# A change to a kernel

A Trainium2 kernel in raw Bass. Each change is traced through the code before it is run; then its result is given, and at the end why.

## The inputs

The reference program's inputs, by name, type and shape:

~~~text
L0_attn_x: float32 [16, 256, 128]
L0_attn_gamma: float32 [1, 1, 128]
L0_attn_beta: float32 [1, 1, 128]
L0_attn_w_qkv: float32 [128, 384]
L0_attn_w_out: float32 [128, 128]
L0_attn_b_out: float32 [128]
L0_ffn_gate_w: float32 [8, 128]
L0_ffn_w1: float32 [8, 128, 128]
L0_ffn_w2: float32 [8, 128, 128]
L0_ffn_w3: float32 [8, 128, 128]
L0_ffn_sw1: float32 [128, 128]
L0_ffn_sw2: float32 [128, 128]
L0_ffn_sw3: float32 [128, 128]
L0_ffn_expert_bias: float32 [8]
L1_attn_Wq: float32 [128, 1024]
L1_attn_Wk: float32 [128, 1024]
L1_attn_Wv: float32 [128, 1024]
L1_attn_Wo: float32 [1024, 128]
L1_attn_Kq: float32 [16, 64, 64]
L1_attn_Kk: float32 [16, 64, 64]
L1_ffn_Wqkv: float32 [6, 128, 3072]
L1_ffn_q_scale: float32 [6, 64]
L1_ffn_k_scale: float32 [6, 64]
L1_ffn_Wo: float32 [6, 1024, 128]
L1_ffn_ln_g: float32 [6, 128]
L1_ffn_ln_b: float32 [6, 128]
L1_ffn_W1: float32 [6, 128, 682]
L1_ffn_b1: float32 [6, 682]
L1_ffn_W2: float32 [6, 341, 128]
L1_ffn_b2: float32 [6, 128]
~~~

## The kernel

This version passes the check below. Parts that the changes do not touch are left out, as marked.

~~~python
from contextlib import ExitStack
import numpy as np
import concourse.bass as bass
from concourse import mybir
F32 = mybir.dt.float32
F32R = mybir.dt.float32r
BF16 = mybir.dt.bfloat16
I32 = mybir.dt.int32
ACT = mybir.ActivationFunctionType
ALU = mybir.AluOpType
AX = mybir.AxisListType
P = 128
D = 128
NBLK = 32
NSEQ = 16
SEQ = 256
H = 16
HD = 64
INNER = H * HD
PAIRS = H // 2
DEPTH = 6
WIN = 32
FH = 341
FT = [(0, 128), (128, 128), (256, 85)]
# ... lines 25 to 31 stand in the diff
def norm_stats(nc, ctx, X, tag, residual=None):
    def sb(name, shape):
        return ctx.enter_context(nc.sbuf_tensor(name + tag, shape, F32))
    mean = sb("mean", [P, NBLK])
    rstd = sb("rstd", [P, NBLK])
    with ExitStack() as inner:
        def sem(name):
            return inner.enter_context(nc.semaphore(name + tag))
        st = inner.enter_context(nc.sbuf_tensor("lst" + tag, [P, NBLK, 6], F32))
        mv = inner.enter_context(nc.sbuf_tensor("lmv" + tag, [P, NBLK, 2], F32))
# ... lines 42 to 48 stand in the diff
        powered = sem("powered")
        block = inner.enter_context(nc.Block())
        parts = [slice(0, NBLK // 2), slice(NBLK // 2, NBLK)]
        @block.vector
        def _(dve):
            dve.memset(half[:], -0.5).then_inc(half_set, 1)
            if residual is not None:
                for part in parts:
                    dve.tensor_tensor(X[:, part], X[:, part], residual[:, part], ALU.add).then_inc(with_residual, 1)
            for a, part in enumerate(parts):
                if residual is not None:
                    dve.wait_ge(with_residual, a + 1)
# ... lines 61 to 68 left out
                dve.tensor_scalar(ve[:, part], mv[:, part, 1], EPS_LN, None, ALU.add).then_inc(kept, 1)
# ... lines 70 to 78 left out
def norm_stage(nc, X, tag, residual=None, keep=None):
    with ExitStack() as ctx:
        mean, rstd = norm_stats(nc, ctx, X, tag, residual)
        applied = ctx.enter_context(nc.semaphore("applied" + tag))
# ... lines 83 to 95 left out
def linear_stage(nc, X, c, w):
    with ExitStack() as ctx:
        def sb(name, shape, dt=F32):
            return ctx.enter_context(nc.sbuf_tensor(name, shape, dt))
        counters = []
        def sem(name):
            counters.append(ctx.enter_context(nc.semaphore(name)))
            return counters[-1]
        def psum(name):
            return ctx.enter_context(nc.psum_tensor(name, [P, 512], F32))
# ... lines 106 to 124 left out
        oT = sb("a_oT", [P, GS, SEQ])
# ... lines 126 to 129 left out
        loaded = ctx.enter_context(nc.semaphore("a_loaded"))
        normed = sem("a_normed")
# ... lines 132 to 150 left out
        def _(sp):
# ... lines 152 to 157 left out
            sp.dma_start(bout[:], w["b_out"].rearrange("(o d) -> o d", o=1).to_broadcast([P, D])).then_inc(loaded, 16)
# ... lines 159 to 161 left out
        def _(pe):
            pe.wait_ge(loaded, LOADED)
            with pe.Fori(0, NSEQ // GS) as g:
                for u in range(GS):
                    pe.wait_ge(normed, count(2 * GS * g + 2 * u + 2))
# ... lines 167 to 224 left out
        def _(act):
            act.wait_ge(loaded, LOADED)
            with act.Fori(0, NSEQ // GS) as g:
# ... lines 228 to 231 left out
                for u in range(GS):
# ... lines 233 to 235 left out
                    act.activation(q[:, u], K[u % 2][:, SEQ:2 * SEQ], ACT.Copy).then_inc(q_drained, 1)
                for u in range(GS):
                    act.wait_ge(turn_full, count(2 * GS * g + GS + u + 1))
                    act.activation(ket[:, u], A[u % 2][:, 0:SEQ], ACT.Copy).then_inc(turn_drained, 1)
                for u in range(GS):
                    act.wait_ge(o_full, count(GS * g + u + 1))
                    act.activation(oT[:, u], R[u % 2][:, 0:SEQ], ACT.Copy).then_inc(o_drained, 1)
        @block.vector
        def _(dve):
            dve.wait_ge(loaded, LOADED)
            with dve.Fori(0, NSEQ // GS) as g:
                dve.wait_ge(turn_full, count(2 * GS * g))
                for u in range(2 * GS):
                    b = 2 * GS * g + u
                    dve.tensor_scalar(xn[:, u], X[:, bass.ds(b, 1), :].rearrange("p o d -> p (o d)"),
                                      mean[:, bass.ds(b, 1)], rstd[:, bass.ds(b, 1)],
                                      ALU.subtract, ALU.mult).then_inc(normed, 1)
# ... lines 253 to 269 left out
                for u in range(GS):
                    dve.wait_ge(y_full, count(GS * g + u + 1))
                    x = X[:, bass.ds(2 * GS * g + 2 * u, 2), :]
                    dve.scalar_tensor_tensor(out=x, in0=x, scalar=2.0,
                                             in1=R[u % 2][:, 0:SEQ].rearrange("p (k d) -> p k d", k=2),
                                             op0=ALU.mult, op1=ALU.add).then_inc(y_summed, 1)
                    dve.wait_ge(y_summed, count(GS * g + u + 1))
                    dve.tensor_tensor(x, x, bout[:, None, :].to_broadcast([P, 2, D]), ALU.add).then_inc(y_added, 1)
                dve.wait_ge(y_added, count(GS * g + GS))
def expert_stage(nc, X, c, w):
    NE = 8
    with ExitStack() as ctx:
        def sb(name, shape, dt=F32):
            return ctx.enter_context(nc.sbuf_tensor(name, shape, dt))
        counters = []
        def sem(name):
            counters.append(ctx.enter_context(nc.semaphore(name)))
            return counters[-1]
        def psum(name):
            return ctx.enter_context(nc.psum_tensor(name, [P, 512], F32))
# ... lines 290 to 301 left out
        first = sb("e_first", [P, NBLK])
# ... lines 303 to 315 left out
        loaded = ctx.enter_context(nc.semaphore("e_loaded"))
# ... lines 317 to 330 left out
        mixed = sem("e_mixed")
# ... lines 332 to 356 left out
        def _(pe):
# ... lines 358 to 371 left out
            with pe.Fori(0, NI) as i:
                turn_x(NI + i)
                for s in range(UN + 4):
# ... lines 375 to 389 left out
                    if s >= 4:
# ... lines 391 to 399 left out
                        pe.matmul(ob[k % 2][:, 0:P], ggT[:, r % 2], w2[:, e], start=(e == 0),
                                  stop=(e == NE)).then_inc(mixed, 1)
        @block.scalar
        def _(act):
            def take_x(i):
                act.wait_ge(x_turned, count(i + 1))
                act.activation(xT[:].rearrange("p k t -> p (k t)"), xb[:], ACT.Copy).then_inc(x_ready, 1)
# ... lines 407 to 414 left out
            with act.Fori(0, NI) as i:
                take_x(NI + i)
                act.wait_ge(coeffs, count(2 * i + 2))
                for s in range(UN + 3):
# ... lines 419 to 424 left out
                    if s >= 3:
# ... lines 426 to 428 left out
                        if r >= 2:
                            act.wait_ge(mixed, count(u - 1))
# ... lines 431 to 497 left out
def feature_stage(nc, X, c, w):
    with ExitStack() as ctx:
        def sb(name, shape, dt=F32):
            return ctx.enter_context(nc.sbuf_tensor(name, shape, dt))
        counters = []
        def sem(name):
            counters.append(ctx.enter_context(nc.semaphore(name)))
            return counters[-1]
        def psum(name, n=512):
            return ctx.enter_context(nc.psum_tensor(name, [P, n], F32))
# ... lines 508 to 520 left out
        V = sb("g_V", [P, 2, 2, H, HD + 1])
        qT = sb("g_qT", [P, 2, H, SEQ])
        kT = sb("g_kT", [P, 2, H, SEQ])
        at = sb("g_at", [P, 2, 3 * P])
        zs = sb("g_zs", [P, 2, 4])
        zr = sb("g_zr", [P, 2, 4])
        on = sb("g_on", [P, 2, H, HD])
        oT = sb("g_oT", [P, PAIRS, SEQ])
# ... lines 529 to 531 left out
        acc = [psum("g_acc0"), psum("g_acc1")]
# ... lines 533 to 540 left out
        proj_drained = sem("g_proj_drained")
# ... lines 542 to 552 left out
        mixed = sem("g_mixed")
        z_kept = sem("g_z_kept")
        z_recip = sem("g_z_recip")
        head_out = sem("g_head_out")
# ... lines 557 to 574 left out
        def _(pe):
# ... lines 576 to 598 left out
            def scores(n, par, h, first):
                N = n * H + h
                if h == 0:
                    pe.wait_ge(turn_kept, count(n * F_TURN + F_TURN))
                    pe.wait_ge(proj_drained, count(n * F_PROJ + F_PROJ))
                if not (first and h < 2):
                    pe.wait_ge(masked, count(N - 1))
# ... lines 606 to 609 left out
            def mix(n, par, h, first=False):
                N = n * H + h
                pe.wait_ge(masked, count(N + 1))
                if h % 2 == 0 and not (first and h < 4):
                    pe.wait_ge(head_out, count(n * PAIRS + h // 2 - 1))
                a, o = at[:, h % 2], (h % 2) * 130
                bank = acc[h // 2 % 2]
                pe.matmul(bank[:, o:o + 65], a[:, 0:P], V[:, par, 0, h], start=True, stop=True)
                pe.matmul(bank[:, o + 65:o + 130], a[:, P:SEQ], V[:, par, 0, h], start=True, stop=False)
                pe.matmul(bank[:, o + 65:o + 130], a[:, SEQ:SEQ + P], V[:, par, 1, h],
                          start=False, stop=True).then_inc(mixed, 1)
            def turn_out(n, q):
                pe.wait_ge(head_out, count(n * PAIRS + 2 * q + 2))
# ... lines 623 to 638 left out
            def heads(n, par, first=False, ahead=2):
                for h in range(H):
                    scores(n, par, h, first)
                    if ahead >= 1:
                        project(n + 1, h)
                    if ahead >= 2:
                        project(n + 2, h - H)
                    if ahead >= 1:
                        turn_features(n + 1, h)
                    if ahead >= 2:
                        turn_features(n + 2, h - H)
                    if h >= F_MIX_LAG:
                        mix(n, par, h - F_MIX_LAG, first)
                    elif not first:
                        mix(n - 1, 1 - par, h + H - F_MIX_LAG)
                    if h in F_OUT_TURN_STEPS:
                        turn_out(n, F_OUT_TURN_STEPS.index(h))
                    if h + H in F_OUT_TURN_STEPS and not first:
                        turn_out(n - 1, F_OUT_TURN_STEPS.index(h + H))
                    if h in F_OUT_STEPS and not first:
                        out_product(n - 1, F_OUT_STEPS.index(h))
# ... lines 660 to 689 left out
        def _(act):
# ... lines 691 to 697 left out
            def project(n, par, step, first=False):
                for slot in [i for i, at_step in enumerate(F_PROJ_STEPS) if at_step == step]:
# ... lines 700 to 711 left out
                    t.then_inc(proj_drained, 1)
# ... lines 713 to 715 left out
            def drain_out(n, q):
# ... lines 717 to 719 left out
                act.activation(oT[:, 2 * q:2 * q + 2], tur[:].rearrange("p (r t) -> p r t", t=SEQ),
                               ACT.Copy).then_inc(oT_ready, 1)
            def heads(n, par, first=False, ahead=2):
                for h in range(H):
                    if ahead >= 1:
                        project(n + 1, 1 - par, h)
                    if ahead >= 2:
                        project(n + 2, par, h - H)
                    if ahead >= 1:
                        exponentials(n + 1, h)
                    if ahead >= 2:
                        exponentials(n + 2, h - H)
                    if h in F_OUT_TURN_STEPS:
                        drain_out(n, F_OUT_TURN_STEPS.index(h))
                    if h + H in F_OUT_TURN_STEPS and not first:
                        drain_out(n - 1, F_OUT_TURN_STEPS.index(h + H))
# ... lines 736 to 753 left out
        def _(dve):
            def maxima(n, unit, first):
                j = n * 4 + unit
                k, part = divmod(unit, 2)
                dve.wait_ge(proj_drained, count(n * F_PROJ + f_slot_qkv(k, part) + 1))
# ... lines 759 to 761 left out
                dve.tensor_reduce(hi[:, part, 0], f, AX.X, ALU.max).then_inc(largest, 1)
            def minima(n, unit, first):
# ... lines 764 to 768 left out
                dve.tensor_reduce(hi[:, part, 1], f, AX.X, ALU.min).then_inc(smallest, 1)
            def sums(n, unit, first):
# ... lines 771 to 775 left out
                dve.tensor_reduce(es[:, part], ex[:, part], AX.X, ALU.add).then_inc(summed, 1)
# ... lines 777 to 793 left out
            def mask(n, h, first):
                N = n * H + h
                dve.wait_ge(scored, count(N + 1))
                if not (first and h < 2):
                    dve.wait_ge(mixed, count(N - 1))
                dve.tensor_tensor(at[:, h % 2], sco[h % 2][:, 0:3 * P], tri[:], ALU.mult).then_inc(masked, 1)
            def drain_pair(n, r, first=False):
                Q = n * PAIRS + r
                dve.wait_ge(mixed, count(n * H + 2 * r + 2))
                a = acc[r % 2][:, 0:260].rearrange("p (h k d) -> p h k d", h=2, k=2)
                z, zi = zs[:, r % 2], zr[:, r % 2]
                dve.tensor_scalar(z.rearrange("p (h k) -> p h k", h=2), a[:, :, :, HD], 1e-12, None,
                                  ALU.add).then_inc(z_kept, 1)
# ... lines 807 to 811 left out
                dve.tensor_tensor(on[:, :, 2 * r:2 * r + 2].rearrange("p k h d -> p h k d"), a[:, :, :, 0:HD],
                                  zi.rearrange("p (h k) -> p h k", h=2)[:, :, :, None].to_broadcast([P, 2, 2, HD]),
                                  ALU.mult).then_inc(head_out, 1)
            def add_attn(n):
                dve.wait_ge(projected, count(n + 1))
                x = X[:, bass.ds(2 * n, 2), :]
                dve.tensor_tensor(x, x, wop[:, 0:SEQ].rearrange("p (k d) -> p k d", k=2), ALU.add).then_inc(added, 1)
            def heads(n, par, first=False, ahead=2):
                for h in range(H):
                    if (h - F_DRAIN_LAG) % 2 == 0:
                        if h >= F_DRAIN_LAG:
                            drain_pair(n, (h - F_DRAIN_LAG) // 2, first)
                        elif not first:
                            drain_pair(n - 1, PAIRS + (h - F_DRAIN_LAG) // 2)
                    if ahead >= 1:
                        softmaxes(n + 1, h)
                    if ahead >= 2:
                        softmaxes(n + 2, h - H)
                    mask(n, h, first)
                    if ahead >= 1:
                        keep_features(n + 1, 1 - par, h)
                    if ahead >= 2:
                        keep_features(n + 2, par, h - H)
                    if h == F_ADD_STEP and not first:
                        add_attn(n - 1)
            dve.memset(V[:].rearrange("p a k h d -> p (a k h) d")[:, :, HD:HD + 1], 1.0).then_inc(ones_set, 1)
            dve.wait_ge(loaded, LOADED)
            for j in range(4):
                dve.wait_ge(folded, count(j + 1))
                part, a = divmod(j, 2)
                to = wf[:, part * INNER:(part + 1) * INNER].rearrange("p (r a f) -> p r a f", a=2, f=HD)
                dve.tensor_copy(to[:, :, a], sco[a][:].rearrange("p (r f) -> p r f", f=HD)).then_inc(fold_kept, 1)
# ... lines 844 to 902 left out
PROJ = 13
TURN = 8
NEWTON = 12
# ... lines 906 to 911 left out
STEPS = 16
# ... lines 913 to 922 left out
ROWS = 16
# ... lines 924 to 926 left out
    step = FIRST_STEP + 3 * (g - 1) + t
    return () if g == 0 else (step,) if step < STEPS - 2 else (step, step + 1)
def deep_stage(nc, X, c, w):
    with ExitStack() as ctx:
        def sb(name, shape, dt=F32):
            return ctx.enter_context(nc.sbuf_tensor(name, shape, dt))
        counters = []
        def sem(name):
            counters.append(ctx.enter_context(nc.semaphore(name)))
            return counters[-1]
# ... lines 937 to 955 left out
        raw = sb("raw", [P, 2, 2, INNER])
        spare = sb("spare", [P, 4 * INNER])
        t2 = spare[:, 0:2 * INNER].rearrange("p (a n) -> p a n", a=2)
        sq = spare[:, 2 * INNER:4 * INNER].rearrange("p (a n) -> p a n", a=2)
        wqkv = spare[:, 0:3 * INNER]
# ... lines 961 to 966 left out
        sesqui = sb("sesqui", [P, 4 * H])
        half = sb("half", [P, 4])
        V = sb("V", [P, 2, 2, INNER])
        qT = sb("qT", [P, 2, PAIRS, SEQ])
        kT = sb("kT", [P, 2, PAIRS, SEQ])
# ... lines 972 to 981 stand in the diff
            return ap if len(shape) == 1 else ap.rearrange("p (a n) -> p a n", a=shape[0])
        mask32 = within(0, 512)
        xs4 = within(0, 4, D)
        xn = within(512, 4, D)
# ... lines 986 to 997 left out
        def psum(name, banks=1):
            shape = [P, 512] if banks == 1 else [P, banks, 512]
            return ctx.enter_context(nc.psum_tensor(name, shape, F32))
        sco = psum("sco", 2)
        acc = [psum("acc0"), psum("acc1")]
# ... lines 1003 to 1006 left out
        gate_ps, up_ps, out_ps = [sco[:, 0], sco[:, 1]], [acc[0][:], acc[1][:]], aux
        trn_ps = back_ps = wop
        def gen_of(slot, single):
            return gen0 if single or slot % 2 == 0 else aux
        const_in = ctx.enter_context(nc.semaphore("const_in"))
# ... lines 1012 to 1017 stand in the diff
        w1_high = sem("w1_high")
        w1_low = sem("w1_low")
        x_high = sem("x_high")
        f_low = sem("f_low")
        tables = sem("tables")
        staged = sem("staged")
        proj_full = sem("proj_full")
        proj_drained = sem("proj_drained")
# ... lines 1026 to 1035 left out
        rotated = sem("rotated")
        scored = sem("scored")
        maxed = sem("maxed")
        lowered = sem("lowered")
        exped = sem("exped")
# ... lines 1041 to 1047 stand in the diff
        attn_added = sem("attn_added")
        f_staged = sem("f_staged")
        f_bias = sem("f_bias")
        f_t1 = sem("f_t1")
        f_shifted = sem("f_shifted")
# ... lines 1053 to 1069 left out
        def _(sp):
# ... lines 1071 to 1074 left out
            def load_attn(l):
                sp.wait_ge(rotated, count(l * NSEQ * 4))
                sp.wait_ge(const_in, 32)
                sp.dma_start(wqkv, w["Wqkv"][bass.ds(l, 1)].rearrange("o d n -> (o d) n")).then_inc(wqkv_in, 16)
                sp.wait_ge(tables, count(l))
                sp.wait_ge(const_in, 32)
                sp.dma_start(qks[:, 0], w["q_scale"][bass.ds(l, 1)].to_broadcast([P, HD])).then_inc(attn_w_in, 16)
                sp.dma_start(qks[:, 1], w["k_scale"][bass.ds(l, 1)].to_broadcast([P, HD])).then_inc(attn_w_in, 16)
                sp.wait_ge(projected, count(l * NSEQ))
                sp.wait_ge(const_in, 32)
                sp.dma_start(wo[:], w["Wo"][bass.ds(l, 1)].rearrange("o (r p) n -> p (o r) n", p=P)).then_inc(attn_w_in, 16)
            def load_ffn(l):
                sp.wait_ge(f_added, count(l * 8))
                sp.wait_ge(const_in, 32)
                sp.dma_start(w1[:], w["W1"][bass.ds(l, 1)].rearrange("o d n -> (o d) n")).then_inc(ffn_w_in, 16)
                sp.dma_start(w2[:, 0:2], w["W2"][bass.ds(l, 1), 0:256].rearrange("o (r p) n -> p (o r) n", p=P)).then_inc(ffn_w_in, 16)
                sp.dma_start(w2[0:85, 2], w["W2"][bass.ds(l, 1), 256:FH].rearrange("o p n -> (o p) n")).then_inc(ffn_w_in, 16)
                sp.dma_start(b1[:], w["b1"][bass.ds(l, 1)].rearrange("o p t -> (o p) t")).then_inc(ffn_w_in, 16)
# ... lines 1093 to 1105 stand in the diff
                pe.matmul(to, a_hi, b_lo, start=True, stop=False)
                pe.matmul(to, a_lo, b_hi, start=False, stop=False)
                return pe.matmul(to, a_hi, b_hi, start=False, stop=True)
            def project(n, step, single=False):
                if step not in PROJ_STEPS:
# ... lines 1111 to 1113 left out
                pe.wait_ge(proj_drained, count(n * PROJ + (slot if single or slot < 2 else slot - 1)))
# ... lines 1115 to 1118 left out
                else:
                    k, part, a = PROJ_ORDER[slot - 1]
                    at = part * INNER + a * 512
                    t = split_product(gen[:], xT_hi[:, k * P:(k + 1) * P], xT_lo[:, k * P:(k + 1) * P],
                                      wqkv_hi[:, at:at + 512], wqkv_lo[:, at:at + 512])
                t.then_inc(proj_full, 1)
            def turn_qk(n, step):
# ... lines 1126 to 1131 left out
                for r in range(4):
                    at = (4 * a + r) * P
                    t = pe.transpose(trn[:, r * P:(r + 1) * P], raw[:, k, part, at:at + P], c["ident"][:])
                t.then_inc(turn_full, 1)
            def scores(n, par, o, j):
                N = 2 * n + o
                if j == 0:
                    pe.wait_ge(turn_kept, count(n * TURN + TURNED_FOR[o]))
                    pe.wait_ge(lowered, count(N))
                    for hp in range(2):
                        pe.matmul(sco[:, hp], identb[:], mask[:], start=True, stop=True)
                r = 4 * o + j
                for k in range(2):
                    for g in range(4):
                        q = k * P + g * WIN
                        back = 0 if q == 0 else WIN
                        at = (2 * j + k) * HD + WIN - back
                        for hp in range(2):
                            lo = 64 * hp
                            t = pe.matmul(sco[g * WIN:g * WIN + WIN, hp, at:at + back + WIN],
                                          qT[lo:lo + 64, par, r, q:q + WIN], kT[lo:lo + 64, par, r, q - back:q + WIN],
# ... lines 1153 to 1177 stand in the diff
                    pe.wait_ge(attn_added, count(n))
                for r in range(PAIRS):
                    t = pe.matmul(wop[:, k * P:(k + 1) * P], oT[:, r, k * P:(k + 1) * P], wo[:, r],
                                  start=(r == 0), stop=(r == PAIRS - 1))
                if k == 1:
                    t.then_inc(projected, 1)
            def attend(n, par, step, first=False):
                if step in range(0, 4):
# ... lines 1186 to 1195 stand in the diff
                for h in range(STEPS):
                    if not first:
                        attend(n - 1, 1 - par, h + STEPS)
                    attend(n, par, h, first)
                    if ahead >= 1:
                        project(n + 1, h)
                    if ahead >= 2:
                        project(n + 2, h - STEPS)
                    if ahead >= 1:
                        turn_qk(n + 1, h)
            def prepare(l, step):
                n = l * NSEQ
                if step == FIRST_STEP:
                    pe.wait_ge(attn_w_in, (l + 1) * ATTN_W)
# ... lines 1210 to 1212 left out
                project(n + 1, step - STEPS, True)
# ... lines 1214 to 1242 left out
            def f_hidden(m, t):
                at, rows = FT[t]
# ... lines 1245 to 1253 left out
                split_product(gate_ps[t % 2][0:rows, :], w1_hi[:, FH + at:FH + at + rows],
                              w1_lo[:, FH + at:FH + at + rows], xnT_hi[:], xnT_lo[:]).then_inc(f_gate, 1)
# ... lines 1256 to 1275 left out
            def layer(l, last):
                attention(l)
                pe.wait_ge(attn_added, count((l + 1) * NSEQ))
                pe.wait_ge(ffn_w_in, (l + 1) * FFN_W)
                pe.wait_ge(w1_high, count(l + 1))
                pe.wait_ge(w1_low, count(l + 1))
                f_in(8 * l)
                f_return(8 * l)
                f_norm(8 * l)
                if last:
                    with pe.Fori(0, 7) as g:
                        feed(l, g, True, False)
                    feed(l, 7, False, False)
                else:
                    for g in range(8):
                        feed(l, g, g < 7, True)
            pe.wait_ge(filled, count(FILLED))
# ... lines 1293 to 1299 left out
        def _(act):
            def project(n, par, step, single=False, first=False):
# ... lines 1302 to 1305 left out
                act.wait_ge(proj_full, count(n * PROJ + slot + 1))
                if slot == 0:
                    act.activation(xT_hi[0:64, 0:SEQ], gen[0:64, 0:SEQ], ACT.Copy)
                    act.activation(xT_hi[64:128, 1:SEQ + 1], gen[64:128, 0:SEQ], ACT.Copy).then_inc(x_high, 1)
                else:
                    k, part, a = PROJ_ORDER[slot - 1]
                    cols = slice(a * 512, a * 512 + 512)
                    if part == 2:
                        act.activation(V[:, par, k, cols], gen[:], ACT.Copy).then_inc(proj_drained, 1)
                    else:
                        act.activation(raw[:, k, part, cols], gen[:], ACT.Copy)
                        if a == 0 and not (first and k == 0):
                            act.wait_ge(reduced, count(n * 4 + 2 * k + part - 1))
                        act.activation(sq[:, part, cols], gen[:], ACT.Square).then_inc(proj_drained, 1)
            def keep_turn(n, par, step):
                if step not in TURN_STEPS:
                    return
                slot = TURN_STEPS.index(step)
                k, part, a = TURN_ORDER[slot]
                act.wait_ge(turn_full, count(n * TURN + slot + 1))
                act.activation((qT, kT)[part][:, par, 4 * a:4 * a + 4, k * P:(k + 1) * P],
                               trn[:].rearrange("p (r t) -> p r t", t=P), ACT.Copy).then_inc(turn_kept, 1)
# ... lines 1328 to 1348 stand in the diff
                cols = slice(piece * INNER, (piece + 1) * INNER)
                t = act.activation(wqkv_hi[:, cols], wqkv[:, cols], ACT.Copy)
                if piece == 2:
                    t.then_inc(wqkv_high, 1)
            def split_w1(l):
                act.wait_ge(ffn_w_in, (l + 1) * FFN_W)
                act.activation(w1_hi[:], w1[:], ACT.Copy).then_inc(w1_high, 1)
            def heads(n, par, first=False, ahead=2, split=None):
                for h in range(STEPS):
                    if not first:
                        attend(n - 1, h + STEPS)
                    attend(n, h)
                    if ahead >= 1:
                        project(n + 1, 1 - par, h)
                    if ahead >= 2:
                        project(n + 2, par, h - STEPS)
                    if ahead >= 1:
                        keep_turn(n + 1, 1 - par, h)
                    if ahead == 0 and split is not None and h in SPLIT_STEPS:
                        split_wqkv(split, SPLIT_STEPS.index(h))
# ... lines 1369 to 1396 left out
            def f_gelus(m, t):
                rows = FT[t][1]
# ... lines 1399 to 1402 left out
                act.activation(gl[0:rows, t % 2], gate_ps[t % 2][0:rows, :], ACT.Gelu,
                               bias=b1[0:rows, 3 + t:4 + t]).then_inc(f_gelu, 1)
# ... lines 1405 to 1415 left out
            def layer(l, last):
                act.preload_act_table(ACT.Exp)
                attention(l, last)
                act.preload_act_table(ACT.Gelu)
                act.wait_ge(attn_added, count((l + 1) * NSEQ))
                act.wait_ge(ffn_w_in, (l + 1) * FFN_W)
                f_shift(8 * l)
                f_affine(8 * l)
                if last:
                    with act.Fori(0, 7) as g:
                        feed(l, g, True, False)
                    feed(l, 7, False, False)
                else:
                    for g in range(8):
                        feed(l, g, g < 7, True)
            act.wait_ge(filled, count(DVE_FILLS))
            act.activation(xT_hi[64:128, 0:1], zero[64:128, 0:1], ACT.Copy)
            act.activation(xT_lo[64:128, 0:1], zero[64:128, 0:1], ACT.Copy).then_inc(filled, 1)
# ... lines 1434 to 1442 left out
        def _(dve):
            def heads_of(ap):
                return ap.rearrange("p (h d) -> p h d", d=HD)
            def reduce_sq(n, k, part):
                j = 2 * k + part
                dve.wait_ge(proj_drained, count(n * PROJ + slot_qkv(k, part) + 1))
                dve.tensor_reduce(ss[:, j * H:(j + 1) * H], heads_of(sq[:, part]), AX.X, ALU.add).then_inc(reduced, 1)
# ... lines 1450 to 1455 left out
            def add_parts(n, k, part):
                j = n * 4 + 2 * k + part
                dve.wait_ge(cos_part, count(j + 1))
                dve.tensor_tensor(raw[:, k, part], raw[:, k, part], t2[:, part], ALU.add).then_inc(summed, 1)
# ... lines 1460 to 1477 left out
                if step == SEED_STEP:
                    seeds(n)
            def highest(n, o):
                N = 2 * n + o
                dve.wait_ge(scored, count(N + 1))
# ... lines 1483 to 1511 stand in the diff
                dve.tensor_tensor(x, x, wop[:, 0:SEQ].rearrange("p (k d) -> p k d", k=2),
                                  ALU.add).then_inc(attn_added, 1)
            def attend(n, step, l, s, first=False):
                if step in (4, 12):
# ... lines 1516 to 1532 stand in the diff
                    if ahead >= 2:
                        project(n + 2, h - STEPS)
            def low_x(n):
                dve.wait_ge(x_high, count(n + 1))
                dve.tensor_tensor(xT_lo[0:64, 0:SEQ], gen0[0:64, 0:SEQ], xT_hi[0:64, 0:SEQ].bitcast(F32), ALU.subtract)
                dve.tensor_tensor(xT_lo[64:128, 1:SEQ + 1], gen0[64:128, 0:SEQ],
                                  xT_hi[64:128, 1:SEQ + 1].bitcast(F32), ALU.subtract).then_inc(proj_drained, 1)
            def make_tables(l):
                dve.wait_ge(attn_w_in, (l + 1) * ATTN_W)
# ... lines 1542 to 1568 left out
            def f_stat(m):
# ... lines 1570 to 1581 left out
                dve.tensor_scalar(ve[:], mv[:, :, 1], EPS_LN, None, ALU.add).then_inc(f_ve, 1)
# ... lines 1583 to 1587 left out
            def f_gated(m, t):
                rows = FT[t][1]
# ... lines 1590 to 1594 left out
                dve.scalar_tensor_tensor(out=hT[0:rows, t], in0=up_ps[t % 2][0:rows, :],
                                         scalar=b1[0:rows, t:t + 1], in1=gl[0:rows, t % 2],
                                         op0=ALU.add, op1=ALU.mult).then_inc(f_h, 1)
            def f_add(m, g):
# ... lines 1599 to 1601 left out
                dve.tensor_tensor(x, x, out_ps[:].rearrange("p (k d) -> p k d", k=4), ALU.add).then_inc(f_added, 1)
# ... lines 1603 to 1619 left out
            def layer(l, last):
                attention(l)
                dve.wait_ge(ffn_w_in, (l + 1) * FFN_W)
                f_stat(8 * l)
                f_normal(8 * l)
                f_low_part(8 * l)
                if last:
                    with dve.Fori(0, 7) as g:
                        feed(l, g, True, False)
                    feed(l, 7, False, False)
                else:
                    for g in range(8):
                        feed(l, g, g < 7, True)
                        if g == 0:
                            make_tables(l + 1)
            dve.memset(half[:], -0.5).then_inc(filled, 1)
            dve.memset(xT4[64:128, :, 0:1], 0.0).then_inc(filled, 1)
# ... lines 1637 to 1643 stand in the diff
            make_tables(0)
            for step in range(FIRST_STEP, STEPS):
                prepare(0, step)
            if DEPTH > 1:
                with dve.Fori(0, DEPTH - 1) as l:
                    layer(l, last=False)
            layer(DEPTH - 1, last=True)
        @block.gpsimd
        def _(pool):
            def sine(n, k, part, first):
                j = n * 4 + 2 * k + part
                pool.wait_ge(proj_drained, count(n * PROJ + slot_qkv(k, part) + 1))
# ... lines 1656 to 1659 left out
                for a in range(2):
                    pool.tensor_tensor(dst[:, :, a], src[:, :, 1 - a],
                                       table[:, part, 1, k, 32 * a:32 * a + 32][:, None, :].to_broadcast([P, H, 32]),
                                       ALU.mult).then_inc(sin_part, 1)
            def inverse(n):
# ... lines 1665 to 1668 left out
                for i in range(3):
                    at = n * NEWTON + 4 * i
                    pool.wait_ge(newton, count(at + 1))
                    pool.tensor_tensor(na[:], rs[:], hx[:], ALU.mult).then_inc(newton, 1)
                    pool.wait_ge(newton, count(at + 2))
                    pool.tensor_tensor(na[:], na[:], rs[:], ALU.mult).then_inc(newton, 1)
                    pool.wait_ge(newton, count(at + 3))
                    pool.tensor_tensor(na[:], sesqui[:], na[:], ALU.subtract).then_inc(newton, 1)
                    pool.wait_ge(newton, count(at + 4))
                    pool.tensor_tensor(rs[:], rs[:], na[:], ALU.mult).then_inc(newton if i < 2 else inv_norm, 1)
            def scale(n, k, part):
# ... lines 1680 to 1683 left out
                at = (2 * k + part) * H
                pool.tensor_tensor(x, x, rs[:, at:at + H][:, :, None].to_broadcast([P, H, HD]),
                                   ALU.mult).then_inc(rotated, 1)
            def stage(l, s):
                if isinstance(s, int):
                    if s > 0:
                        pool.wait_ge(proj_full, count((l * NSEQ + s - 1) * PROJ + 1))
                    pool.tensor_tensor(xs[:], X[:, 2 * s:2 * s + 2], zero[:, None, :].to_broadcast([P, 2, D]),
                                       ALU.add).then_inc(staged, 1)
                else:
                    pool.wait_ge(proj_full, count((l * NSEQ + s - 1) * PROJ + 1))
# ... lines 1695 to 1702 left out
                for j in range(4):
                    if step == SCALE_STEPS[j]:
                        scale(n, j // 2, j % 2)
                if step == STAGE_STEP:
                    stage(l, s)
# ... lines 1708 to 1714 stand in the diff
                    normalise(n, step // 8)
            def heads(l, s, ahead=2):
                for h in range(STEPS):
                    attend(l * NSEQ + s, h)
                    if ahead >= 1:
                        project(l, s + 1, h)
                    if ahead >= 2:
                        project(l, s + 2, h - STEPS)
            def prepare(l, step, first=False):
                project(l, 0, step, first)
                project(l, 1, step - STEPS)
# ... lines 1726 to 1731 left out
            def f_stage(l, g):
# ... lines 1733 to 1735 left out
                if isinstance(g, int):
                    pool.tensor_tensor(xs4, x, zero[:, None, :].to_broadcast([P, 4, D]), ALU.add).then_inc(f_staged, 1)
# ... lines 1738 to 1741 left out
                pool.tensor_tensor(x, x, b2[:, None, :].to_broadcast([P, 4, D]), ALU.add).then_inc(f_bias, 1)
# ... lines 1743 to 1749 left out
            def layer(l, last):
                heads(l, 0)
                with pool.Fori(1, NSEQ - 2) as s:
                    heads(l, s)
                heads(l, NSEQ - 2, ahead=1)
                heads(l, NSEQ - 1, ahead=0)
                if not last:
                    low_wqkv(l + 1)
                low_w1(l)
                pool.wait_ge(attn_added, count((l + 1) * NSEQ))
                pool.wait_ge(ffn_w_in, (l + 1) * FFN_W)
                f_stage(l, 0)
                if last:
                    with pool.Fori(1, 8) as g:
                        f_stage(l, g)
                else:
                    for g in range(1, 8):
                        f_stage(l, g)
                        prepare_beside(l, g - 1)
                    prepare_beside(l, 7)
            pool.wait_ge(filled, count(FILLED))
# ... lines 1771 to 1778 left out
def network(nc, c, w, out):
    with ExitStack() as ctx:
        X = ctx.enter_context(nc.sbuf_tensor("X", [P, NBLK, D], F32))
        ident = ctx.enter_context(nc.sbuf_tensor("ident", [P, P], F32))
        x_in = ctx.enter_context(nc.semaphore("x_in"))
        x_out = ctx.enter_context(nc.semaphore("x_out"))
# ... lines 1785 to 1811 left out
def shape_constants():
# ... lines 1813 to 1817 left out
    base = (half + f(0.4 * HD)) / f(1.4 * HD)
# ... lines 1819 to 1851 left out
        for t, (at, rows) in enumerate(FT):
# ... lines 1853 to 1869 left out
~~~

## The check

Each version is built for the chip and then run in the instruction-level simulator with its race detector on. The run must end, and the outputs must be finite and agree with the reference within bounds. A version can fail by a data race, a semaphore race, a deadlock, NaN or inf, wrong values, a read of memory that it has not written, or a refusal by the build. The simulator fills memory that was never written with NaN and refuses most reads of bytes that still belong to an earlier tile.

## Change 1, to the kernel above

~~~diff
--- before.py
+++ after.py
@@ -25,7 +25,7 @@
 EPS_LN = 1e-5
 NEG = -1.0e30
 MAGIC = float(np.array([0x5EF759DF], np.uint32).view(np.float32)[0])
-DVE_FILLS = 8
+DVE_FILLS = 7
 FILLED = DVE_FILLS + 1
 def count(n):
     return n + 1
@@ -42,7 +42,7 @@
         ve = inner.enter_context(nc.sbuf_tensor("lve" + tag, [P, NBLK], F32))
         half = inner.enter_context(nc.sbuf_tensor("lhalf" + tag, [P, NBLK], F32))
         half_set = sem("half_set")
-        with_residual = sem("with_residual")
+        with_residual = None if residual is None else sem("with_residual")
         stats = sem("stats")
         means = sem("means")
         kept = sem("kept")
@@ -972,10 +972,11 @@
         mx = sb("mx", [P, ROWS])
         den = sb("den", [P, 2, ROWS])
         rden = sb("rden", [P, 2, ROWS])
-        prT = sb("prT", [P, 2, ROWS, P + WIN])
+        Vs = sb("Vs", [P, 2, 2, INNER])
+        E = sb("E", [P, ROWS, HD])
         room = sb("room", [P, 4096])
         oT = room[:, 0:PAIRS * SEQ].rearrange("p (r t) -> p r t", t=SEQ)
-        E = room[:, PAIRS * SEQ:4096].rearrange("p (o s j) -> p o s j", o=2, s=ROWS)
+        T = room[:, PAIRS * SEQ:4096].rearrange("p (o s j) -> p o s j", o=2, s=ROWS)
         def within(start, *shape):
             size = int(np.prod(shape))
             ap = room[:, start:start + size]
@@ -1012,6 +1013,7 @@
         wqkv_in = ctx.enter_context(nc.semaphore("wqkv_in"))
         attn_w_in = ctx.enter_context(nc.semaphore("attn_w_in"))
         ffn_w_in = ctx.enter_context(nc.semaphore("ffn_w_in"))
+        v_moved = [ctx.enter_context(nc.semaphore("v_moved0")), ctx.enter_context(nc.semaphore("v_moved1"))]
         filled = sem("filled")
         wqkv_high = sem("wqkv_high")
         wqkv_low = sem("wqkv_low")
@@ -1041,7 +1043,8 @@
         totalled = sem("totalled")
         recips = sem("recips")
         normed = sem("normed")
-        scattered = sem("scattered")
+        flipped = sem("flipped")
+        half_mixed = sem("half_mixed")
         mixed = sem("mixed")
         head_out = sem("head_out")
         projected = sem("projected")
@@ -1093,13 +1096,23 @@
                 sp.dma_start(lng[:], w["ln_g"][bass.ds(l, 1)].rearrange("o (p i) -> (o p) i", i=1)).then_inc(ffn_w_in, 16)
                 sp.dma_start(lnb[:], w["ln_b"][bass.ds(l, 1)].rearrange("o (p i) -> (o p) i", i=1)).then_inc(ffn_w_in, 16)
                 sp.dma_start(b2[:], w["b2"][bass.ds(l, 1)].to_broadcast([P, D])).then_inc(ffn_w_in, 16)
-            load_attn(0)
-            load_ffn(0)
+            def move_v(n, par):
+                sp.wait_ge(proj_drained, count(n * PROJ + PROJ))
+                sp.dma_start(Vs[WIN:P, par], V[0:P - WIN, par]).then_inc(v_moved[par], 16)
+                sp.dma_start(Vs[0:WIN, par, 1], V[P - WIN:P, par, 0]).then_inc(v_moved[par], 16)
+            def layer(l):
+                load_attn(l)
+                move_v(l * NSEQ, 0)
+                load_ffn(l)
+                move_v(l * NSEQ + 1, 1)
+                with sp.Fori(1, NSEQ // 2) as i:
+                    move_v(l * NSEQ + 2 * i, 0)
+                    move_v(l * NSEQ + 2 * i + 1, 1)
+            layer(0)
             if DEPTH > 1:
                 with sp.Fori(1, DEPTH) as l:
-                    load_attn(l)
-                    load_ffn(l)
-        WQKV, ATTN_W, FFN_W = 16, 48, 112
+                    layer(l)
+        WQKV, ATTN_W, FFN_W, V_MOVES = 16, 48, 112, 32
         @block.tensor
         def _(pe):
             def split_product(to, a_hi, a_lo, b_hi, b_lo):
@@ -1153,25 +1166,31 @@
                                           start=False, stop=True, skip_group_check=True)
                 if j == 3:
                     t.then_inc(scored, 1)
-            def mix(n, par, o, j, first):
+            def mix(n, par, o, late, first):
                 N = 2 * n + o
-                b = j // 2
-                if j == 0:
-                    pe.wait_ge(scattered, count(N + 1))
-                if j % 2 == 0 and not (first and o == 0):
-                    pe.wait_ge(head_out, count(2 * N + b - 1))
-                base = SEQ * (j % 2)
-                for k in range(2):
-                    for hp in range(2):
-                        lo, h, s = 64 * hp, 8 * o + 2 * j + hp, 8 * hp + 2 * j + k
-                        if k == 0:
-                            t = pe.matmul(acc[b][lo:lo + 64, base:base + P + WIN], V[:, par, 0, h * HD:(h + 1) * HD],
-                                          prT[:, o, s, :], start=True, stop=True)
-                        else:
-                            t = pe.matmul(acc[b][lo:lo + 64, base + P:base + SEQ], V[:, par, 1, h * HD:(h + 1) * HD],
-                                          prT[:, o, s, 0:P], start=False, stop=True, skip_group_check=True)
-                if j % 2 == 1:
-                    t.then_inc(mixed, 1)
+                if late == 0:
+                    pe.wait_ge(flipped, count(N + 1))
+                    pe.wait_ge(v_moved[par], (n - par) * (V_MOVES // 2) + V_MOVES)
+                    if not (first and o == 0):
+                        pe.wait_ge(head_out, count(2 * N))
+                else:
+                    pe.wait_ge(half_mixed, count(N + 1))
+                for j in range(4):
+                    for k in range(2):
+                        at = (4 * j + 2 * k + late) * WIN
+                        for back in range(2):
+                            for b in range(2):
+                                g = 2 * late + b
+                                if back and k == 0 and g == 0:
+                                    continue
+                                rows = slice(g * WIN, g * WIN + WIN)
+                                for hp in range(2):
+                                    lo, h, s = 64 * hp, 8 * o + 2 * j + hp, 8 * hp + 2 * j + k
+                                    t = pe.matmul(acc[b][lo:lo + 64, at:at + WIN],
+                                                  (Vs if back else V)[rows, par, k, h * HD:(h + 1) * HD],
+                                                  T[rows, o, s, WIN - WIN * back:2 * WIN - WIN * back],
+                                                  start=back == 0, stop=True, skip_group_check=True)
+                t.then_inc(mixed if late else half_mixed, 1)
             def out_product(n, k):
                 if k == 0:
                     pe.wait_ge(head_out, count(4 * n + 4))
@@ -1186,10 +1205,10 @@
                     scores(n, par, 0, step)
                 if step in range(8, 12):
                     scores(n, par, 1, step - 8)
-                if step in range(12, 16):
-                    mix(n, par, 0, step - 12, first)
-                if step in range(20, 24):
-                    mix(n, par, 1, step - 20, first)
+                if step in (12, 14):
+                    mix(n, par, 0, (step - 12) // 2, first)
+                if step in (20, 22):
+                    mix(n, par, 1, (step - 20) // 2, first)
                 if step in (25, 26):
                     out_product(n, step - 25)
             def heads(n, par, first=False, ahead=2):
@@ -1328,21 +1347,21 @@
             def exps(n, o):
                 N = 2 * n + o
                 act.wait_ge(lowered, count(N + 1))
-                e = E[:, o].rearrange("p s j -> p (s j)")
+                e = E[:].rearrange("p s j -> p (s j)")
                 act.activation(e, e, ACT.Exp).then_inc(exped, 1)
             def drain_mix(n, o, b):
-                act.wait_ge(mixed, count(4 * n + 2 * o + b + 1))
+                act.wait_ge(mixed, count(2 * n + o + 1))
                 if o == 0 and b == 0:
                     act.wait_ge(projected, count(n))
-                r = 4 * o + 2 * b
-                act.activation(oT[:, r:r + 2, :].rearrange("p r t -> p (r t)"), acc[b][:], ACT.Copy).then_inc(head_out, 1)
+                to = oT[:, 4 * o:4 * o + 4, :].rearrange("p r t -> p (r t)").rearrange("p (c b q) -> p c b q", b=2, q=WIN)
+                act.activation(to[:, :, b], acc[b][:].rearrange("p (c q) -> p c q", q=WIN), ACT.Copy).then_inc(head_out, 1)
             def attend(n, step):
                 if step in (5, 13):
                     exps(n, step // 8)
-                if step in (14, 16):
-                    drain_mix(n, 0, (step - 14) // 2)
-                if step in (22, 24):
-                    drain_mix(n, 1, (step - 22) // 2)
+                if step in (15, 16):
+                    drain_mix(n, 0, step - 15)
+                if step in (23, 24):
+                    drain_mix(n, 1, step - 23)
             def split_wqkv(l, piece):
                 if piece == 0:
                     act.wait_ge(wqkv_in, (l + 1) * WQKV)
@@ -1483,29 +1502,21 @@
                 s = sco[:].rearrange("p b (c j) -> p (b c) j", j=HD)
                 dve.tensor_reduce(mx[:], s, AX.X, ALU.max).then_inc(maxed, 1)
                 dve.wait_ge(maxed, count(N + 1))
-                dve.tensor_tensor(E[:, o], s, mx[:][:, :, None].to_broadcast([P, ROWS, HD]),
+                dve.tensor_tensor(E[:], s, mx[:][:, :, None].to_broadcast([P, ROWS, HD]),
                                   ALU.subtract).then_inc(lowered, 1)
             def totals(n, o):
                 N = 2 * n + o
                 dve.wait_ge(exped, count(N + 1))
-                dve.tensor_reduce(den[:, o], E[:, o], AX.X, ALU.add).then_inc(totalled, 1)
+                dve.tensor_reduce(den[:, o], E[:], AX.X, ALU.add).then_inc(totalled, 1)
                 dve.wait_ge(totalled, count(N + 1))
                 dve.reciprocal(rden[:, o], den[:, o]).then_inc(recips, 1)
-            def scatter(n, o, b, first):
+            def flip(n, o, first):
                 N = 2 * n + o
-                if b == 1:
-                    dve.wait_ge(normed, count(N + 1))
-                    if not first:
-                        dve.wait_ge(mixed, count(2 * N - 2))
-                    for g in range(4):
-                        q = slice(g * WIN, g * WIN + WIN)
-                        dve.transpose(prT[q, o, :, q], E[q, o, :, WIN:2 * WIN])
-                else:
-                    for g in range(1, 4):
-                        q, before = slice(g * WIN, g * WIN + WIN), slice(g * WIN - WIN, g * WIN)
-                        dve.transpose(prT[before, o, :, q], E[q, o, :, 0:WIN])
-                    dve.transpose(prT[P - WIN:P, o, 0:ROWS:2, P:P + WIN],
-                                  E[0:WIN, o, 1:ROWS:2, 0:WIN]).then_inc(scattered, 1)
+                dve.wait_ge(normed, count(N + 1))
+                if not first:
+                    dve.wait_ge(mixed, count(N - 1))
+                dve.transpose(T[:, o].rearrange("p s j -> p (s j)"),
+                              E[:].rearrange("p s j -> p (s j)")).then_inc(flipped, 1)
             def add_attn(n, l, s):
                 dve.wait_ge(projected, count(n + 1))
                 x = X[:, bass.ds(2 * s, 2), :]
@@ -1516,17 +1527,15 @@
                     highest(n, step // 8)
                 if step in (6, 14):
                     totals(n, step // 8)
-                if step in (8, 9):
-                    scatter(n, 0, 9 - step, first)
-                if step in (16, 17):
-                    scatter(n, 1, 17 - step, first)
+                if step in (9, 17):
+                    flip(n, step // 16, first)
                 if step == 27:
                     add_attn(n, l, s)
-            def heads(l, s, par, first=False, second=False, ahead=2):
+            def heads(l, s, par, first=False, ahead=2):
                 n = l * NSEQ + s
                 for h in range(STEPS):
                     if not first:
-                        attend(n - 1, h + STEPS, l, s - 1, second)
+                        attend(n - 1, h + STEPS, l, s - 1, first=False)
                     attend(n, h, l, s, first)
                     if ahead >= 1:
                         project(n + 1, h)
@@ -1637,7 +1646,6 @@
             dve.memset(zero[:], 0.0).then_inc(filled, 1)
             dve.memset(sesqui[:], 1.5).then_inc(filled, 1)
             dve.memset(magic[:], MAGIC).then_inc(filled, 1)
-            dve.memset(prT[:], 0.0).then_inc(filled, 1)
             dve.wait_ge(const_in, 32)
             dve.tensor_copy(mask[:], mask32).then_inc(filled, 1)
             dve.tensor_copy(identb[:], c["ident"][:]).then_inc(filled, 1)
@@ -1708,7 +1716,7 @@
             def normalise(n, o):
                 N = 2 * n + o
                 pool.wait_ge(recips, count(N + 1))
-                pool.tensor_tensor(E[:, o], E[:, o], rden[:, o][:, :, None].to_broadcast([P, ROWS, HD]),
+                pool.tensor_tensor(E[:], E[:], rden[:, o][:, :, None].to_broadcast([P, ROWS, HD]),
                                    ALU.mult).then_inc(normed, 1)
             def attend(n, step):
                 if step in (7, 15):
~~~

### Trace

1. Diff in order.
 - `DVE_FILLS` goes 8 to 7, so `FILLED` goes 9 to 8.
 - `with_residual` is created only when a residual exists.
 - `prT` goes; `Vs` [P,2,2,1024] and `E` [P,16,64] arrive; the old `E` range of `room` is named `T`.
 - `v_moved[0..1]` are plain semaphores outside `counters`. `scattered` goes; `flipped` and `half_mixed` arrive.
 - SP gains `move_v` DMAs and a new layer order.
 - PE `mix` is rewritten on `acc[0..1]`, at steps 12, 14, 20, 22.
 - ACT `exps` uses the single `E`; `drain_mix` uses a new layout, at steps 15, 16, 23, 24.
 - DVE: `highest` and `totals` use the single `E`; `flip` replaces `scatter`; `second` is dropped; the `prT` memset goes.
 - Pool `normalise` works on the single `E`.

2. Fills. DVE increments `filled` at `half`, `xT4`, `zero`, `sesqui`, `magic`, `mask`, `identb`: seven. ACT waits `count(DVE_FILLS)` and adds one, so `FILLED` is 8. The count closes.

3. Residual. `with_residual` is incremented and waited only under `residual is not None` in the printed lines. Lines 61 to 68 are untouched and left out.

4. Space. `prT` took 2\*16\*160\*4 = 20480 bytes. `Vs` takes 16384 and `E` takes 4096, again 20480. `T` is 2\*16\*64 = 2048 elements, exactly `room[2048:4096]`. No growth.

5. Are all bytes of `Vs` that PE reads written? `Vs[WIN:P, par]` receives `V[0:96, par]` for both k. `Vs[0:WIN, par, 1]` receives `V[96:128, par, 0]`. `Vs[0:32, par, 0]` is never written. Its only reader would be back=1, k=0, g=0, and `if back and k == 0 and g == 0: continue` skips that. For k=1, g=0 the previous window is the last of block 0, which is what was moved. For g=2, rows 64:96 hold V rows 32:64, the previous window.

6. Transpose meaning. `flip` transposes `E` as [128, 1024]. The Trainium skill says of VectorE transposes that 32x32 blocks are transposed independently and no full transpose results. So `T[g rows, o, s, 32:64]` holds current keys by queries, and columns 0:32 hold previous keys by queries. The slice `WIN - WIN*back` gives 32 for back=0 and 0 for back=1. The contraction runs over 32 keys, with V or `Vs` on the same rows. Both operands start on the same partition, and 96 with K=32 is a legal row tile position.

7. Score index. PE writes `sco[:, hp, (2*j+k)*HD...]`, which is row s = 8hp+2j+k; `mix` uses the same s. Head 8o+2j+hp goes to partitions `lo:lo+64` and oT row 4o+j, as `wo` packed in pairs requires.

8. Output layout. For j=3, k=1, late=1, b=1: at = (12+2+1)\*32 = 480, ending at 512, in `acc[1]`, g=3. The drain views 4\*256 columns as c, b, q with c=15, b=1: t = 15\*64+32 = 992 = 3\*256+224, and 224 = 128+96. That is block 1, window 3. For j=0, k=0, late=0, b=0 it is column 0. Layout agrees.

9. Written bits. Does a `start=True` destroy an open sum? Per (j,k) the order is back=0 on acc0/hp0, acc0/hp1, acc1/hp0, acc1/hp1, then back=1 on the same columns. hp0 covers quadrants 0 and 1, hp1 quadrants 2 and 3. A start clears bits over its bank and quadrants, so another hp or b does not touch them. The next (j,k) start comes after both terms of the previous one are in, and clearing leaves data. Sums survive.

10. Row tiles in one bank. Two row tiles must not write one bank together, per the Trainium skill's PSUM page. late=0 gives acc0 row tile 0 and acc1 row tile 1; late=1 gives acc0 row tile 2 and acc1 row tile 3. Between them stands `pe.wait_ge(half_mixed, count(N + 1))`, incremented by the last matmul; matmuls complete in order. The next group's row tile 0 waits `head_out` at `count(2*N)`, after both drains. In a layer's first group that wait is skipped, but for l>=1 the FFN's use of acc was read by DVE before the next attention, and those drains precede. Closed.

11. `mixed` now counts one per group. Drain waits `count(2n+o+1)`: n=0,o=0 needs one; n=1,o=1 needs four. `flip` waits `count(N - 1)`: groups up to N-2 mixed, the last user of `T[:, o]`. For n=0,o=1, now called with first=False, it is `count(0)`, the base value. `head_out` is still two per group, so `4*n + 4` in `out_product` holds.

12. Single `E`. Group 0: lowered at 4, exp at 5, totals at 6, Pool at 7, flip at 9. The next `highest` writes at 12, on the same DVE queue as the flip; flip waited `normed`, which covers ACT and Pool. Group 1: write at 12, flip at 17, which is h=1 of the next sequence, before h=4. The skill describes the next op starting only when the pipe has emptied unless not held. The remaining question is whether a later writer could pass an unfinished reader: `tensor_reduce` into `mx` and a wait on `maxed` stand between, and a strict FIFO completes the reader first.

13. `v_moved` arithmetic. These semaphores have no extra one. For n=0: 0\*16+32 = 32. For n=5, par=1: 4\*16+32 = 96, three moves of 32. For n=95: 94\*16+32 = 1536, 48 moves. Could move n+2's increments meet the wait of n? Move n+2 needs all 13 of `proj_drained` for n+2. Its V slots must come after the mixes of n that read what they overwrite in `V[par]`.

14. Is that last claim supported? `PROJ_STEPS` is left out. The old mix ended at step 23 and the new one ends at 22, while the old drain reached full `mixed` at 24 and the new one at 23. Either chain that protected V (`proj_full` from PE in order, or ACT's drain wait) is now earlier. PE's mix also waited `v_moved`, so the DMA's read of V is ordered ahead of it; the reuse of `Vs` is ordered behind it by SP's wait on `proj_drained`.

15. `proj_drained` at n\*13+13: can n+1's slot 0 fill the count? PE waits `count((n+1)*PROJ)` before slot 0 of n+1, so no.

16. Deadlock on SP. In layer l, `load_attn(l)` waits on layer l-1 only; `move_v(l*16, 0)` waits on a projection needing `wqkv`, already issued. `load_ffn(l)` follows and waits `f_added` of l-1. The moves then run in sequence order, and the later `load_attn(l+1)` waits `rotated`, while none of those projections needs that load. PE's mix at 14 precedes ACT's drain at 15, and nothing printed makes PE wait on later ACT work. No cycle.

17. Aliases of `room`. `T` is written later than old `E` was and last read by PE before `projected`, which precedes `attn_added`; the FFN waits that.

18. `heads` on DVE loses `second`. The callers in lines 1542 to 1568 are left out; whether one names it cannot be seen.

19. Weighing: no printed line yields a fault. The riskiest new access is the DMA into `Vs` against PE's reads, closed by `sp.wait_ge(proj_drained, count(n * PROJ + PROJ))`; next are the row tiles, closed by `half_mixed`. The forecast is a pass, with residual doubt over the unseen callers and builder checks.

Verdict before the run: it passes the check (chance of passing: 80 in 100).

### Result

The version passed the check. It also gave the right result on a Trainium2 chip.

## Why change 1 passed

A near version failed with a semaphore race:

~~~text
SemaphoreRace: PE (I-6778) waits for semaphore $195 v_moved >= 32, which can be met by SP (I-6232) (incremented it to 16), SP (I-6233) (incremented it to 32) and also by SP (I-6244) (incremented it to 48), SP (I-6245) (incremented it to 64): on hardware the wait may pass after either.
~~~

From that version to this one:

~~~diff
--- before.py
+++ after.py
@@ -43,5 +43,5 @@
         half = inner.enter_context(nc.sbuf_tensor("lhalf" + tag, [P, NBLK], F32))
         half_set = sem("half_set")
-        with_residual = sem("with_residual")
+        with_residual = None if residual is None else sem("with_residual")
         stats = sem("stats")
         means = sem("means")
@@ -1014,5 +1014,5 @@
         attn_w_in = ctx.enter_context(nc.semaphore("attn_w_in"))
         ffn_w_in = ctx.enter_context(nc.semaphore("ffn_w_in"))
-        v_moved = ctx.enter_context(nc.semaphore("v_moved"))
+        v_moved = [ctx.enter_context(nc.semaphore("v_moved0")), ctx.enter_context(nc.semaphore("v_moved1"))]
         filled = sem("filled")
         wqkv_high = sem("wqkv_high")
@@ -1099,6 +1099,6 @@
             def move_v(n, par):
                 sp.wait_ge(proj_drained, count(n * PROJ + PROJ))
-                sp.dma_start(Vs[WIN:P, par], V[0:P - WIN, par]).then_inc(v_moved, 16)
-                sp.dma_start(Vs[0:WIN, par, 1], V[P - WIN:P, par, 0]).then_inc(v_moved, 16)
+                sp.dma_start(Vs[WIN:P, par], V[0:P - WIN, par]).then_inc(v_moved[par], 16)
+                sp.dma_start(Vs[0:WIN, par, 1], V[P - WIN:P, par, 0]).then_inc(v_moved[par], 16)
             def layer(l):
                 load_attn(l)
@@ -1171,5 +1171,5 @@
                 if late == 0:
                     pe.wait_ge(flipped, count(N + 1))
-                    pe.wait_ge(v_moved, (n + 1) * V_MOVES)
+                    pe.wait_ge(v_moved[par], (n - par) * (V_MOVES // 2) + V_MOVES)
                     if not (first and o == 0):
                         pe.wait_ge(head_out, count(2 * N))
~~~

The easiest place to break was PE's wait for the copies into `Vs`. A DMA raises its semaphore by 16 through engines that finish independently. By the Trainium skill's DMA page, an in-flight slot therefore needs its own semaphore: a later DMA's early increments can fill an earlier one's count.

`move_v(n)` and `move_v(n + 1)` can be in flight together, since SP never waits for the first to land. In the near version both raised one `v_moved`. For n=0, PE waited for 32. The message lists I-6232 and I-6233 reaching 32, and I-6244 and I-6245 reaching 64, as increments that can meet that wait. These are likely the first two moves. PE could have read `Vs` before its rows landed.

Now the pair is `v_moved[par]`, raised by 32 per move of that parity. The wait is `(n - par) * (V_MOVES // 2) + V_MOVES`: 32 for n=0 and n=1, 64 for n=2 and n=3.

The next same-parity move first needs `sp.wait_ge(proj_drained, count(n * PROJ + PROJ))` for n+2. Its last projection is likely issued by PE in `heads(n + 1)`, after PE's `late == 0` wait of `heads(n)`, though `PROJ_STEPS` is left out.

The trace in hindsight. The forecast was right. Step 13 came nearest: its values 32, 96 and 1536 recount correctly, and it asks whether move n+2 can meet the wait of n. It never asks about move n+1, the pair in the message, and never says that the split by parity is what keeps that pair apart.

Step 19 is at best half right in "closed by `sp.wait_ge(proj_drained, count(n * PROJ + PROJ))`". That line orders the writes of `V` before the DMA reads them, and for n+2 it holds back the DMA that overwrites the `Vs` slot of n. It does not make PE wait for copied rows to land: `pe.wait_ge(v_moved[par], ...)` does that, and step 19 leaves it out.

Step 14 rested on the left-out `PROJ_STEPS`. The pass settles, for the build and the simulator, the doubt about the DVE callers in step 18; the chip run gave the right result too.

To carry over. When a change adds DMAs whose completion another engine counts, check whether the next transfer's increments are ordered after that wait, or after the increments that it counts. If they are ordered after neither, look for one semaphore per in-flight slot, and for a line that holds back the next transfer on the same slot.
